# A change to a kernel

A Trainium2 kernel in raw Bass. Each change is traced through the code before it is run; then its result is given, and at the end why.

## The inputs

From the reference program:

~~~python
kernel_name = 'mk_adj_ffn_d2_adj_r2_1b211c'
~~~

The reference program's inputs, by name, type and shape:

~~~text
x: float32 [32, 256, 256]
adj: int32 [32, 256, 256]
L0_gnn_Wq: float32 [256, 256]
L0_gnn_bq: float32 [256]
L0_gnn_Wk: float32 [256, 256]
L0_gnn_bk: float32 [256]
L0_gnn_Wv: float32 [256, 256]
L0_gnn_bv: float32 [256]
L0_gnn_Wo: float32 [256, 256]
L0_gnn_bo: float32 [256]
L0_ffn_W_f: float32 [512, 256]
L0_ffn_b_f: float32 [256]
L0_ffn_W_i: float32 [512, 256]
L0_ffn_b_i: float32 [256]
L0_ffn_W_c: float32 [512, 256]
L0_ffn_b_c: float32 [256]
L0_ffn_W_o: float32 [512, 256]
L0_ffn_b_o: float32 [256]
L1_gnn_attn_w: float32 [3, 512]
L1_gnn_attn_b: float32 [3]
L1_gnn_W1: float32 [3, 256, 1024]
L1_gnn_b1: float32 [3, 1024]
L1_gnn_W2: float32 [3, 1024, 256]
L1_gnn_b2: float32 [3, 256]
L1_gnn_g1: float32 [3, 256]
L1_gnn_beta1: float32 [3, 256]
L1_gnn_g2: float32 [3, 256]
L1_gnn_beta2: float32 [3, 256]
L1_ffn_weight: float32 [256, 256]
~~~

## The kernel

This version passes the check below. Parts that the changes do not touch are left out, as marked.

~~~python
from contextlib import ExitStack
import concourse.bass as bass
from concourse import mybir
F32 = mybir.dt.float32
BF16 = mybir.dt.bfloat16
I32 = mybir.dt.int32
ALU = mybir.AluOpType
ACT = mybir.ActivationFunctionType
AX = mybir.AxisListType
P = 128
B, N, D = 32, 256, 256
NT = N // P
KC = D // P
H, HD = 8, 32
HG = P // HD
L = 3
FF = 4 * D
MC = FF // P
# ... lines 19 to 25 left out
def after(eng, sem, value):
    if isinstance(value, int) and value <= 0:
        return
    eng.wait_ge(sem, value)
def alone(eng, sem, value, passed):
    eng.wait_ge(sem, value)
    eng.sem_inc(passed, 1)
# ... lines 33 to 50 left out
def attention_phase(nc, t, a):
    with ExitStack() as ctx:
# ... lines 53 to 56 left out
        def sem(name):
            return ctx.enter_context(nc.semaphore("a_" + name))
# ... lines 59 to 78 left out
        weights_in, rows_in, bqs_done = sem("weights_in"), sem("rows_in"), sem("bqs_done")
        x_in, adj_in = sem("x_in"), sem("adj_in")
        selfadj_done, mask_done = sem("selfadj_done"), sem("mask_done")
        stats1_done, mv1_done, veps1_done, rstd1_done, xn_done = (
            sem(n) for n in ("stats1_done", "mv1_done", "veps1_done", "rstd1_done", "xn_done"))
        stats2_done, mv2_done, veps2_done, rstd2_done, xn2_done = (
            sem(n) for n in ("stats2_done", "mv2_done", "veps2_done", "rstd2_done", "xn2_done"))
        xnT_ps, xnT_done, xn2T_ps, xn2T_done = sem("xnT_ps"), sem("xnT_done"), sem("xn2T_ps"), sem("xn2T_done")
        q_ps, k_ps, v_ps = sem("q_ps"), sem("k_ps"), sem("v_ps")
        q_done, k_done, v_done = sem("q_done"), sem("k_done"), sem("v_done")
        scores_ps, max_done, probs_done = sem("scores_ps"), sem("max_done"), sem("probs_done")
        turned_ps, even_done, odd_done = sem("turned_ps"), sem("even_done"), sem("odd_done")
        heads_ps, rden_done, heads_done = sem("heads_ps"), sem("rden_done"), sem("heads_done")
        proj_ps, gated_done, x_done = sem("proj_ps"), sem("gated_done"), sem("x_done")
        passed = sem("passed")
        with nc.Block() as block:
            @block.sync
            def _(sp):
# ... lines 97 to 104 left out
                with nc.allow_non_contiguous_dma(reason="bias columns"):
                    sp.dma_start(bq_col[:, :], a["L0_gnn_bq"].rearrange("(c p) -> p c", p=P)).then_inc(rows_in, 16)
                    sp.dma_start(bk_col[:, :], a["L0_gnn_bk"].rearrange("(c p) -> p c", p=P)).then_inc(rows_in, 16)
                sp.dma_start(bv_row[:, :], a["L0_gnn_bv"].partition_broadcast(P)).then_inc(rows_in, 16)
                sp.dma_start(bo_row[:, :], a["L0_gnn_bo"].partition_broadcast(P)).then_inc(rows_in, 16)
                with sp.Fori(1, B) as b:
                    load(b)
            @block.gpsimd
            def _(pool):
                def rsqrt1(b):
                    pool.wait_ge(mv1_done, b + 1)
                    pool.tensor_tensor(veps1[:, :, 0], mv1[:, :, 1], t.eps[:, :], ALU.add).then_inc(veps1_done, 1)
                    pool.wait_ge(veps1_done, b + 1)
                    pool.tensor_tensor(rstd1[:, :, 0], veps1[:, :, 0], t.power[:, :], ALU.pow).then_inc(rstd1_done, 1)
                def rsqrt2(b):
                    pool.wait_ge(mv2_done, b + 1)
                    pool.tensor_tensor(veps2[:, :, 0], mv2[:, :, 1], t.eps[:, :], ALU.add).then_inc(veps2_done, 1)
                    pool.wait_ge(veps2_done, b + 1)
                    pool.tensor_tensor(rstd2[:, :, 0], veps2[:, :, 0], t.power[:, :], ALU.pow).then_inc(rstd2_done, 1)
                rsqrt1(0)
                with pool.Fori(0, B - 1) as b:
                    rsqrt1(b + 1)
# ... lines 127 to 129 left out
            def _(act):
# ... lines 131 to 171 left out
                with act.Fori(1, B - 1) as b:
# ... lines 173 to 175 left out
            def _(dve):
                def masks(b):
# ... lines 178 to 181 left out
                    for it in range(NT):
                        own, rest = slice(it * P, (it + 1) * P), slice((1 - it) * P, (2 - it) * P)
                        dve.tensor_tensor(selfadj[:, it, own], adj[:, it, own], t.ident[:, :], ALU.add)
# ... lines 185 to 198 left out
                def norm1(b):
                    dve.wait_ge(rstd1_done, b + 1)
                    after(dve, xnT_ps, b)
                    for it in range(NT):
                        last = dve.tensor_scalar(xn[:, it, :], t.x[:, b, it, :], mv1[:, it, 0:1], rstd1[:, it, :],
                                                 ALU.subtract, ALU.mult)
                    last.then_inc(xn_done, 1)
                def v_out(b):
                    dve.wait_ge(v_ps, b + 1)
                    for it in range(NT):
                        last = dve.tensor_tensor(v[:, it, :], v_bank[:, it * D:(it + 1) * D], bv_row[:, :], ALU.add)
                    last.then_inc(v_done, 1)
                def largest(b, h):
                    dve.wait_ge(scores_ps, b * H + h + 1)
                    dve.tensor_reduce(nmax[:, h, :], score_bank[h % 2][:, :].rearrange("p (t k) -> p t k", t=NT), AX.X,
                                      ALU.max, negate=True).then_inc(max_done, 1)
# ... lines 215 to 224 left out
                def residual(b):
                    dve.wait_ge(proj_ps, b + 1)
                    after(dve, xn2T_ps, b)
                    for it in range(NT):
                        last = dve.tensor_tensor(gated[:, it, :], head_bank[:, it * D:(it + 1) * D], bo_row[:, :], ALU.add)
                    last.then_inc(gated_done, 1)
                    dve.wait_ge(gated_done, b + 1)
                    dve.scalar_tensor_tensor(out=t.x[:, b, :, :], in0=gated[:, :, :], scalar=0.0, in1=t.x[:, b, :, :],
                                             op0=ALU.max, op1=ALU.add).then_inc(x_done, 1)
                    alone(dve, x_done, b + 1, passed)
                    for it in range(NT):
                        last = dve.bn_stats(stats2[:, it, :], t.x[:, b, it, :])
                    last.then_inc(stats2_done, 1)
                    alone(dve, stats2_done, b + 1, passed)
                    for it in range(NT):
                        last = dve.bn_aggr(mv2[:, it, :], stats2[:, it, :])
                    last.then_inc(mv2_done, 1)
                def norm2(b):
                    dve.wait_ge(rstd2_done, b + 1)
                    for it in range(NT):
                        last = dve.tensor_scalar(xn2[:, it, :], t.x[:, b, it, :], mv2[:, it, 0:1], rstd2[:, it, :],
                                                 ALU.subtract, ALU.mult)
                    last.then_inc(xn2_done, 1)
# ... lines 248 to 250 left out
                def graph(b, has_prev, has_next):
                    largest(b, 0)
                    largest(b, 1)
                    if has_prev:
                        norm2(b - 1)
                    largest(b, 2)
                    odd_out(b, 1)
                    largest(b, 3)
# ... lines 259 to 262 left out
                    largest(b, 4)
                    odd_out(b, 3)
                    largest(b, 5)
                    heads_out(b, 0)
                    if has_next:
                        norm1(b + 1)
                    largest(b, 6)
                    odd_out(b, 5)
                    largest(b, 7)
# ... lines 272 to 275 left out
                    residual(b)
# ... lines 277 to 279 left out
                norm1(0)
# ... lines 281 to 285 left out
                with dve.Fori(1, B - 1) as b:
                    graph(b, True, True)
                graph(B - 1, True, False)
                norm2(B - 1)
                xn2T_out(B - 1)
            @block.tensor
            def _(pe):
# ... lines 293 to 302 left out
                def turn_xn2(b):
                    pe.wait_ge(xn2_done, b + 1)
                    pe.wait_ge(k_done, min(b + 2, B) if isinstance(b, int) else b + 2)
# ... lines 306 to 322 left out
                def scores(b, h):
                    if h == 0:
                        pe.wait_ge(q_done, b + 1)
                        pe.wait_ge(k_done, b + 1)
                        pe.wait_ge(mask_done, b + 1)
                    after(pe, probs_done, b * H + h - 1)
                    o, c, bank = HD * (h % HG), h // HG, score_bank[h % 2]
                    pe.matmul(bank[:, :], t.identb[:, :], mask[:, :], start=True, stop=False, skip_group_check=True)
                    for it in range(NT):
                        last = pe.matmul(bank[:, it * N:(it + 1) * N], qT[o:o + HD, c, it * P:(it + 1) * P],
                                         kT[o:o + HD, c, :], start=False, stop=True, skip_group_check=True)
                    last.then_inc(scores_ps, 1)
                def turn_probs(b, h):
                    pe.wait_ge(probs_done, b * H + h + 1)
                    after(pe, odd_done if h % 2 else even_done, b * (H // 2) + h // 2)
                    for kt in range(NT):
                        for it in range(NT):
                            last = pe.transpose(turn_bank[h % 2][:, kt * N + it * P:kt * N + (it + 1) * P],
                                                probs[h % 2][:, it, kt * P:(kt + 1) * P], t.ident[:, :])
                    last.then_inc(turned_ps, 1)
# ... lines 343 to 366 left out
                def graph(b, has_prev, has_next):
                    scores(b, 0)
                    scores(b, 1)
                    turn_probs(b, 0)
                    scores(b, 2)
                    turn_probs(b, 1)
                    scores(b, 3)
                    if has_prev:
                        turn_xn2(b - 1)
                    turn_probs(b, 2)
                    scores(b, 4)
                    turn_probs(b, 3)
                    scores(b, 5)
                    weigh(b, 0)
                    turn_probs(b, 4)
                    scores(b, 6)
                    turn_probs(b, 5)
                    scores(b, 7)
                    if has_next:
                        turn_xn(b + 1)
                    turn_probs(b, 6)
                    turn_probs(b, 7)
# ... lines 389 to 399 left out
                with pe.Fori(1, B - 1) as b:
# ... lines 401 to 403 left out
def lstm_phase(nc, t, a, hidden):
    with ExitStack() as ctx:
        def sb(name, shape, dt=F32):
            return ctx.enter_context(nc.sbuf_tensor("l_" + name, shape, dt))
        def sem(name):
            return ctx.enter_context(nc.semaphore("l_" + name))
# ... lines 410 to 418 left out
        weights_in = sem("weights_in")
        xt_done, xt_free, hT_done = sem("xt_done"), sem("xt_free"), sem("hT_done")
        gates_ps, fi_done, cand_done, og_done, tanh_done = (
            sem(n) for n in ("gates_ps", "fi_done", "cand_done", "og_done", "tanh_done"))
        fresh_done, cell_done, h_done = sem("fresh_done"), sem("cell_done"), sem("h_done")
        stored = [sem("stored0"), sem("stored1")]
# ... lines 425 to 427 left out
        with nc.Block() as block:
            @block.sync
            def _(sp):
                for g, n in enumerate(names):
# ... lines 432 to 434 left out
                    for j in range(Q):
# ... lines 436 to 438 left out
                        sp.dma_start(bias[part, g, :], b[j * HQ:(j + 1) * HQ].partition_broadcast(B)).then_inc(weights_in, 16)
                with sp.Fori(0, N // STEPS) as s:
                    for half in range(2):
                        sp.wait_ge(h_done, s * STEPS + (half + 1) * SEG)
# ... lines 443 to 448 left out
            def _(pool):
                with pool.Fori(0, N // 2) as s:
# ... lines 451 to 454 left out
            def _(pe):
                def step(n, u):
# ... lines 457 to 465 left out
                    pe.wait_ge(hT_done, n + 1)
# ... lines 467 to 474 left out
                with pe.Fori(0, N // STEPS) as s:
# ... lines 476 to 478 left out
            def _(act):
# ... lines 480 to 487 left out
                with act.Fori(0, N // STEPS) as s:
# ... lines 489 to 491 left out
            def _(dve):
                def step(s, u):
# ... lines 494 to 500 left out
                    dve.tensor_tensor(cell[:, :], kept[:, :], fresh[:, :], ALU.add).then_inc(cell_done, 1)
# ... lines 502 to 505 left out
                    dve.tensor_tensor(hs[half][:, u % SEG, :], og[:, :], tanh_c[:, :], ALU.mult).then_inc(h_done, 1)
                    dve.wait_ge(h_done, n + 1)
                    dve.transpose(hT[:, :, :], hs[half][:, u % SEG, :]).then_inc(hT_done, 1)
                dve.memset(cell[:, :], 0.0).then_inc(cell_done, 1)
                dve.memset(hT[:, :, :], 0.0).then_inc(hT_done, 1)
                with dve.Fori(0, N // STEPS) as s:
                    for u in range(STEPS):
                        step(s, u)
def nodes_phase(nc, t, a, hidden):
    with ExitStack() as ctx:
        def sb(name, shape, dt=F32):
            return ctx.enter_context(nc.sbuf_tensor("n_" + name, shape, dt))
        def sem(name):
            return ctx.enter_context(nc.semaphore("n_" + name))
# ... lines 520 to 524 left out
        aw_in, product_done = sem("aw_in"), sem("product_done")
        hs_in, x_done, stats_done, mv_done, veps_done, rstd_done, norm_done = (
            [sem(f"{n}{i}") for i in range(2)]
            for n in ("hs_in", "x_done", "stats_done", "mv_done", "veps_done", "rstd_done", "norm_done"))
        passed = sem("passed")
        with nc.Block() as block:
            @block.sync
            def _(sp):
                sp.dma_start(aw[:, :, :], a["L1_gnn_attn_w"][0].rearrange("(s d) -> s d", s=2).partition_broadcast(P)
                             ).then_inc(aw_in, 16)
                with sp.Fori(0, B // 2) as g:
# ... lines 536 to 540 left out
            def _(pool):
                with pool.Fori(0, B // 2) as g:
                    for i in range(2):
                        b = g * 2 + i
                        pool.wait_ge(hs_in[i], g * 16 + 16)
                        pool.tensor_tensor(t.x[:, b, :, :], t.x[:, b, :, :], hs[i][:, :, :], ALU.add).then_inc(x_done[i], 1)
                    for i in range(2):
                        pool.wait_ge(mv_done[i], g + 1)
                        pool.tensor_tensor(veps[i][:, :, 0], mv[i][:, :, 1], t.eps[:, :], ALU.add).then_inc(veps_done[i], 1)
# ... lines 550 to 552 left out
            def _(dve):
                dve.wait_ge(aw_in, 16)
                with dve.Fori(0, B // 2) as g:
# ... lines 556 to 578 left out
def gnn_phase(nc, t, a):
    with ExitStack() as ctx:
# ... lines 581 to 584 left out
        def sem(name):
            return ctx.enter_context(nc.semaphore("g_" + name))
        w1, w2 = sb("w1", [P, KC, FF]), sb("w2", [P, MC, D])
        aw = sb("aw", [P, 2, D])
        g1_row, beta1_row, b2_row, g2_row, beta2_row = (
            sb(n, [P, D]) for n in ("g1_row", "beta1_row", "b2_row", "g2_row", "beta2_row"))
        g1_col, beta1_col, b1_col, ab_col = sb("g1_col", [P, KC]), sb("beta1_col", [P, KC]), sb("b1_col", [P, MC]), sb("ab_col", [P, 1])
        diag = sb("diag", [P, NT, P])
        own, top, lead = sb("own", [P, NT]), sb("top", [P, NT]), sb("lead", [P, NT])
        most, shift, shift2 = sb("most", [P, NT]), sb("shift", [P, NT]), sb("shift2", [P, NT])
        probs = sb("probs", [P, NT, N])
        total, rtotal = sb("total", [P, NT]), sb("rtotal", [P, NT])
        probsT = sb("probsT", [P, NT, N])
        r1, h, hT = sb("r1", [P, NT, D]), sb("h", [P, NT, D]), sb("hT", [P, KC, N])
        steep = r1
        act1 = sb("act1", [P, MC, N])
        r2 = sb("r2", [P, NT, D])
        product = sb("product", [P, D])
        stats1, mv1, veps1, rstd1 = (sb(n, [P, NT, w]) for n, w in (("stats1", 6), ("mv1", 2), ("veps1", 1), ("rstd1", 1)))
        stats2, mv2, veps2, rstd2 = (sb(n, [P, NT, w]) for n, w in (("stats2", 6), ("mv2", 2), ("veps2", 1), ("rstd2", 1)))
# ... lines 605 to 631 stand in the diff
            def _(sp):
                for l in range(L):
                    after(sp, h_done, l * B)
                    after(sp, hT_done, l * B)
                    row = lambda name, dst, done: sp.dma_start(dst[:, :], a[name][l].partition_broadcast(P)).then_inc(done, 16)
                    row("L1_gnn_g1", g1_row, att_in)
                    row("L1_gnn_beta1", beta1_row, att_in)
                    row("L1_gnn_b2", b2_row, att_in)
                    with nc.allow_non_contiguous_dma(reason="columns"):
                        sp.dma_start(g1_col[:, :], a["L1_gnn_g1"][l].rearrange("(c p) -> p c", p=P)).then_inc(att_in, 16)
# ... lines 642 to 660 stand in the diff
                    pool.wait_ge(veps1_done, n + 1)
# ... lines 662 to 689 stand in the diff
                    pool.wait_ge(scaled_done, n + 1)
# ... lines 691 to 704 stand in the diff
                    n = l * B + b
                    act.wait_ge(shift_done, n + 1)
                    after(act, turned_ps, n)
                    after(act, hT_ps, n)
                    after(act, h_done, n)
                    for it in range(NT):
                        act.activation(probs[:, it, :], score_bank[:, it * N:(it + 1) * N], ACT.Exp, bias=shift[:, it:it + 1])
                        last = act.activation(steep[:, it, :], score_bank[:, it * N:(it + 1) * N], ACT.Exp,
                                              bias=shift2[:, it:it + 1], scale=0.2)
# ... lines 714 to 720 stand in the diff
                        for i in range(2):
# ... lines 722 to 734 stand in the diff
                    after(dve, scores_ps, n)
                    for it in range(NT):
                        last = dve.tensor_scalar(diag[:, it, :], t.ident[:, :], pair[:, it, 1:2], None, ALU.mult)
# ... lines 738 to 743 stand in the diff
                    dve.wait_ge(top_done, n + 1)
                    dve.wait_ge(own_done, n + 1)
                    dve.tensor_tensor(lead[:, :], top[:, :], own[:, :], ALU.add).then_inc(lead_done, 1)
                    dve.wait_ge(lead_done, n + 1)
                    dve.scalar_tensor_tensor(out=most[:, :], in0=lead[:, :], scalar=0.2, in1=lead[:, :], op0=ALU.mult,
                                             op1=ALU.max).then_inc(most_done, 1)
                    dve.wait_ge(most_done, n + 1)
                    after(dve, exp_done, n)
# ... lines 752 to 757 stand in the diff
                                                        in1=steep[:, it, :], op0=ALU.mult, op1=ALU.max,
                                                        accum_out=total[:, it:it + 1])
# ... lines 760 to 768 stand in the diff
                    after(dve, h_done, n)
                    for it in range(NT):
                        last = dve.scalar_tensor_tensor(out=r1[:, it, :], in0=agg_bank[:, it * D:(it + 1) * D],
                                                        scalar=rtotal[:, it:it + 1], in1=t.nodes[:, b, it, :],
                                                        op0=ALU.mult, op1=ALU.add)
                    last.then_inc(r1_done, 1)
                    alone(dve, r1_done, n + 1, passed)
                    for it in range(NT):
                        last = dve.bn_stats(stats1[:, it, :], r1[:, it, :])
                    last.then_inc(stats1_done, 1)
# ... lines 779 to 782 left out
                    dve.wait_ge(rstd1_done, n + 1)
# ... lines 784 to 786 left out
                    last.then_inc(norm1_done, 1)
                    dve.wait_ge(hT_ps, n + 1)
                    after(dve, hidden_ps, n * NB)
                    for c in range(KC):
                        last = dve.tensor_scalar(hT[:, c, :], turn_bank[:, c * N:(c + 1) * N], g1_col[:, c:c + 1],
                                                 beta1_col[:, c:c + 1], ALU.mult, ALU.add)
                    last.then_inc(hT_done, 1)
                def feed(l, b):
                    n = l * B + b
                    dve.wait_ge(ff_ps, n + 1)
                    dve.wait_ge(h_done, n + 1)
                    after(dve, nodes_done, n)
                    dve.tensor_tensor(r2[:, :, :], ff_bank[:, :].rearrange("p (t d) -> p t d", t=NT), h[:, :, :],
                                      ALU.add).then_inc(r2_done, 1)
                    alone(dve, r2_done, n + 1, passed)
                    for it in range(NT):
                        last = dve.bn_stats(stats2[:, it, :], r2[:, it, :])
                    last.then_inc(stats2_done, 1)
                    alone(dve, stats2_done, n + 1, passed)
# ... lines 806 to 818 stand in the diff
                        if k == 0:
                            dve.wait_ge(pair_done, B + n)
                        ins = dve.scalar_tensor_tensor(out=product[:, :], in0=t.nodes[:, b, it, :], scalar=1.0,
# ... lines 822 to 832 stand in the diff
                    n = l * B + b
                    pe.wait_ge(diag_done, n + 1)
                    after(pe, exp_done, n)
                    pe.matmul(score_bank[:, :], t.identb[:, :], t.gmask[:, b, :], start=True, stop=False,
                              skip_group_check=True)
                    for it in range(NT):
                        for jt in range(NT):
                            last = pe.matmul(score_bank[:, it * N + jt * P:it * N + (jt + 1) * P], t.ones[:, :],
                                             diag[:, jt, :], start=False, stop=True, skip_group_check=True)
                    last.then_inc(scores_ps, 1)
                def turn_probs(l, b):
                    n = l * B + b
                    pe.wait_ge(probs_done, n + 1)
                    after(pe, hT_done, n)
                    for jt in range(NT):
                        for it in range(NT):
                            last = pe.transpose(turn_bank[:, jt * N + it * P:jt * N + (it + 1) * P],
                                                probs[:, it, jt * P:(jt + 1) * P], t.ident[:, :])
                    last.then_inc(turned_ps, 1)
                def aggregate(l, b):
                    n = l * B + b
                    pe.wait_ge(turned_done, n + 1)
                    after(pe, r1_done, n)
                    for it in range(NT):
                        for jt in range(NT):
                            last = pe.matmul(agg_bank[:, it * D:(it + 1) * D], probsT[:, jt, it * P:(it + 1) * P],
                                             t.nodes[:, b, jt, :], start=(jt == 0), stop=(jt == NT - 1))
                    last.then_inc(agg_ps, 1)
                def turn_h(l, b):
                    n = l * B + b
                    pe.wait_ge(norm1_done, n + 1)
                    pe.wait_ge(turned_done, n + 1)
                    for c in range(KC):
                        for it in range(NT):
                            last = pe.transpose(turn_bank[:, c * N + it * P:c * N + (it + 1) * P],
                                                r1[:, it, c * P:(c + 1) * P], t.ident[:, :])
                    last.then_inc(hT_ps, 1)
                def up(l, b, banks):
# ... lines 871 to 877 stand in the diff
                            m = 2 * q + i
                            for c in range(KC):
                                last = pe.matmul(hidden_bank[q][:, i * N:(i + 1) * N], w1[:, c, m * P:(m + 1) * P],
                                                 hT[:, c, :], start=(c == 0), stop=(c == KC - 1))
                        last.then_inc(hidden_ps, 1)
                def down(l, b, banks):
                    n = l * B + b
                    if banks[0] == 0:
                        after(pe, r2_done, n)
                    for q in banks:
                        pe.wait_ge(gelu_done, n * NB + q + 1)
                        for i in range(2):
                            m = 2 * q + i
                            for it in range(NT):
                                last = pe.matmul(ff_bank[:, it * D:(it + 1) * D], act1[:, m, it * P:(it + 1) * P],
                                                 w2[:, m, :], start=(m == 0 and it == 0), stop=(m == MC - 1),
# ... lines 894 to 918 stand in the diff
    EXPONENT, HALF = 0x7F800000, 0x00400000
    U32 = mybir.dt.uint32
    with ExitStack() as ctx:
        def sb(name, shape, dt=F32):
            return ctx.enter_context(nc.sbuf_tensor("q_" + name, shape, dt))
        def sem(name):
            return ctx.enter_context(nc.semaphore("q_" + name))
        weight, wstep, wsum = (sb(n, [P, KC, D]) for n in ("weight", "wstep", "wsum"))
        wq = sb("wq", [P, KC, D], BF16)
        most, mosts, tops = sb("most", [P, 2]), sb("mosts", [P, B]), sb("tops", [P, 2])
# ... lines 929 to 937 left out
        weight_in, most_done, tops_done, math_done, wq_done, wchain = (
            sem(n) for n in ("weight_in", "most_done", "tops_done", "math_done", "wq_done", "wchain"))
        (x_done, stats_done, mv_done, veps_done, rstd_done, norm_done, scaled_done, val_done, power_done, step_done,
         sum_done, xq_done, turned_ps, turned_done, out_ps, res_done, stored) = ([sem(f"{n}{i}") for i in range(2)] for n in (
# ... lines 942 to 944 left out
        passed = sem("passed")
        with nc.Block() as block:
            @block.sync
            def _(sp):
                sp.dma_start(weight[:, :, :], a["L1_ffn_weight"].rearrange("(c p) n -> p c n", p=P)).then_inc(weight_in, 16)
                with sp.Fori(0, G) as g:
# ... lines 951 to 956 left out
            def _(pool):
                with pool.Fori(0, G) as g:
                    for i in range(2):
                        b = g * 2 + i
                        pool.tensor_tensor(t.x[:, b, :, :], t.x[:, b, :, :], t.nodes[:, b, :, :], ALU.add).then_inc(x_done[i], 1)
                    for i in range(2):
                        pool.wait_ge(mv_done[i], g + 1)
                        pool.tensor_tensor(veps[i][:, :, 0], mv[i][:, :, 1], t.eps[:, :], ALU.add).then_inc(veps_done[i], 1)
# ... lines 965 to 968 left out
                with pool.Fori(0, G) as g:
                    for i in range(2):
                        pool.wait_ge(step_done[i], g + 1)
                        pool.tensor_tensor(total[i][:, :, :], val[i][:, :, :], step_of[i][:, :, :], ALU.add).then_inc(sum_done[i], 1)
# ... lines 973 to 976 left out
            def _(act):
                with act.Fori(0, G) as g:
# ... lines 979 to 983 left out
            def _(pe):
                pe.wait_ge(wq_done, 1)
                with pe.Fori(0, G) as g:
# ... lines 987 to 1002 left out
            def _(dve):
                with dve.Fori(0, G) as g:
# ... lines 1005 to 1048 left out
                dve.tensor_tensor(wsum[:, :, :], weight[:, :, :], wstep[:, :, :], ALU.add).then_inc(wchain, 1)
# ... lines 1050 to 1064 left out
                def result(g, i):
                    dve.wait_ge(out_ps[i], g + 1)
                    dve.wait_ge(stored[i], g * 16)
                    dve.scalar_tensor_tensor(out=res[i][:, :, :], in0=out_bank[i][:, :].rearrange("p (t d) -> p t d", t=NT),
                                             scalar=oscale[:, 0:1], in1=t.x[:, g * 2 + i, :, :], op0=ALU.mult,
                                             op1=ALU.add).then_inc(res_done[i], 1)
                with dve.Fori(0, G) as g:
# ... lines 1072 to 1096 left out
_INS = ['x', 'adj', 'L0_gnn_Wq', 'L0_gnn_bq', 'L0_gnn_Wk', 'L0_gnn_bk', 'L0_gnn_Wv', 'L0_gnn_bv', 'L0_gnn_Wo',
        'L0_gnn_bo', 'L0_ffn_W_f', 'L0_ffn_b_f', 'L0_ffn_W_i', 'L0_ffn_b_i', 'L0_ffn_W_c', 'L0_ffn_b_c',
        'L0_ffn_W_o', 'L0_ffn_b_o', 'L1_gnn_attn_w', 'L1_gnn_attn_b', 'L1_gnn_W1', 'L1_gnn_b1', 'L1_gnn_W2',
        'L1_gnn_b2', 'L1_gnn_g1', 'L1_gnn_beta1', 'L1_gnn_g2', 'L1_gnn_beta2', 'L1_ffn_weight']
# ... lines 1101 to 1115 left out
~~~

## The check

Each version is built for the chip and then run in the instruction-level simulator with its race detector on. The run must end, and the outputs must be finite and agree with the reference within bounds. A version can fail by a data race, a semaphore race, a deadlock, NaN or inf, wrong values, a read of memory that it has not written, or a refusal by the build. The simulator fills memory that was never written with NaN and refuses most reads of bytes that still belong to an earlier tile.

## Change 1, to the kernel above

~~~diff
--- before.py
+++ after.py
@@ -605,27 +605,31 @@
         score_bank, turn_bank, agg_bank, ff_bank = ps("S"), ps("T"), ps("A"), ps("F")
         hidden_bank = [ps(f"H{q}") for q in range(MC // 2)]
         NB = MC // 2
-        att_in, ffn_in = sem("att_in"), sem("ffn_in")
-        ATT_IN, FFN_IN = 6 * 16, 6 * 16
+        att_in, net_in, finish_in = sem("att_in"), sem("net_in"), sem("finish_in")
+        ATT_IN, NET_IN, FINISH_IN = 6 * 16, 3 * 16, 3 * 16
         pair_done, nodes_done = sem("pair_done"), sem("nodes_done")
         (diag_done, scores_ps, own_done, top_done, lead_done, most_done, shift_done, exp_done, probs_done,
          rtotal_done, turned_ps, turned_done, agg_ps, r1_done, stats1_done, mv1_done, veps1_done, rstd1_done,
-         norm1_done, hg_done, hb_done, h_done, hT_ps, hT_done, hidden_ps, gelu_done, ff_ps, r2_done, stats2_done,
+         norm1_done, hg_done, h_done, hT_ps, hT_done, hidden_ps, gelu_done, ff_ps, r2_done, stats2_done,
          mv2_done, veps2_done, rstd2_done, norm2_done, scaled_done, product_done) = (sem(n) for n in (
             "diag_done", "scores_ps", "own_done", "top_done", "lead_done", "most_done", "shift_done", "exp_done",
             "probs_done", "rtotal_done", "turned_ps", "turned_done", "agg_ps", "r1_done", "stats1_done", "mv1_done",
-            "veps1_done", "rstd1_done", "norm1_done", "hg_done", "hb_done", "h_done", "hT_ps", "hT_done",
+            "veps1_done", "rstd1_done", "norm1_done", "hg_done", "h_done", "hT_ps", "hT_done",
             "hidden_ps", "gelu_done", "ff_ps", "r2_done", "stats2_done", "mv2_done", "veps2_done", "rstd2_done",
             "norm2_done", "scaled_done", "product_done"))
-        def walk(eng, attend, both, feed):
-            attend(0, 0)
+        rows_done = sem("rows_done")
+        def walk(eng, start, body, end):
+            start((0, 0))
+            body((0, 1), (0, 0), None)
             with eng.Fori(0, L - 1) as l:
-                with eng.Fori(0, B - 1) as b:
-                    both(l, b, l, b + 1)
-                both(l, B - 1, l + 1, 0)
-            with eng.Fori(0, B - 1) as b:
-                both(L - 1, b, L - 1, b + 1)
-            feed(L - 1, B - 1)
+                with eng.Fori(1, B - 1) as b:
+                    body((l, b + 1), (l, b), (l, b - 1))
+                body((l + 1, 0), (l, B - 1), (l, B - 2))
+                body((l + 1, 1), (l + 1, 0), (l, B - 1))
+            with eng.Fori(1, B - 1) as b:
+                body((L - 1, b + 1), (L - 1, b), (L - 1, b - 1))
+            body(None, (L - 1, B - 1), (L - 1, B - 2))
+            end((L - 1, B - 1))
         passed = sem("passed")
         with nc.Block() as block:
             @block.sync
@@ -642,19 +646,19 @@
                         sp.dma_start(beta1_col[:, :], a["L1_gnn_beta1"][l].rearrange("(c p) -> p c", p=P)).then_inc(att_in, 16)
                         sp.dma_start(ab_col[:, :], a["L1_gnn_attn_b"][l:l + 1].partition_broadcast(P)).then_inc(att_in, 16)
                     after(sp, ff_ps, l * B)
+                    sp.dma_start(w1[:, :, :], a["L1_gnn_W1"][l].rearrange("(c p) n -> p c n", p=P)).then_inc(net_in, 16)
+                    sp.dma_start(w2[:, :, :], a["L1_gnn_W2"][l].rearrange("(c p) n -> p c n", p=P)).then_inc(net_in, 16)
+                    with nc.allow_non_contiguous_dma(reason="columns"):
+                        sp.dma_start(b1_col[:, :], a["L1_gnn_b1"][l].rearrange("(c p) -> p c", p=P)).then_inc(net_in, 16)
                     after(sp, nodes_done, l * B)
                     sp.wait_ge(pair_done, (l + 1) * B)
-                    sp.dma_start(w1[:, :, :], a["L1_gnn_W1"][l].rearrange("(c p) n -> p c n", p=P)).then_inc(ffn_in, 16)
-                    sp.dma_start(w2[:, :, :], a["L1_gnn_W2"][l].rearrange("(c p) n -> p c n", p=P)).then_inc(ffn_in, 16)
-                    with nc.allow_non_contiguous_dma(reason="columns"):
-                        sp.dma_start(b1_col[:, :], a["L1_gnn_b1"][l].rearrange("(c p) -> p c", p=P)).then_inc(ffn_in, 16)
-                    row("L1_gnn_g2", g2_row, ffn_in)
-                    row("L1_gnn_beta2", beta2_row, ffn_in)
+                    row("L1_gnn_g2", g2_row, finish_in)
+                    row("L1_gnn_beta2", beta2_row, finish_in)
                     sp.dma_start(aw[:, :, :], a["L1_gnn_attn_w"][min(l + 1, L - 1)].rearrange("(s d) -> s d", s=2
-                                 ).partition_broadcast(P)).then_inc(ffn_in, 16)
+                                 ).partition_broadcast(P)).then_inc(finish_in, 16)
             @block.gpsimd
             def _(pool):
-                def attend(l, b):
+                def rsqrt1(l, b):
                     n = l * B + b
                     pool.wait_ge(mv1_done, n + 1)
                     pool.tensor_tensor(veps1[:, :, 0], mv1[:, :, 1], t.eps[:, :], ALU.add).then_inc(veps1_done, 1)
@@ -662,28 +666,27 @@
                     pool.tensor_tensor(rstd1[:, :, 0], veps1[:, :, 0], t.power[:, :], ALU.pow).then_inc(rstd1_done, 1)
                 def residual(l, b):
                     n = l * B + b
+                    if isinstance(b, int) and b == 0:
+                        pool.wait_ge(att_in, (l + 1) * ATT_IN)
+                        pool.tensor_tensor(beta1_row[:, :], beta1_row[:, :], b2_row[:, :], ALU.add).then_inc(rows_done, 1)
                     pool.wait_ge(norm1_done, n + 1)
-                    pool.wait_ge(att_in, (l + 1) * ATT_IN)
                     after(pool, r2_done, n)
                     for it in range(NT):
                         last = pool.tensor_tensor(h[:, it, :], r1[:, it, :], g1_row[:, :], ALU.mult)
                     last.then_inc(hg_done, 1)
                     pool.wait_ge(hg_done, n + 1)
+                    pool.wait_ge(rows_done, l + 1)
                     for it in range(NT):
                         last = pool.tensor_tensor(h[:, it, :], h[:, it, :], beta1_row[:, :], ALU.add)
-                    last.then_inc(hb_done, 1)
-                    pool.wait_ge(hb_done, n + 1)
-                    for it in range(NT):
-                        last = pool.tensor_tensor(h[:, it, :], h[:, it, :], b2_row[:, :], ALU.add)
                     last.then_inc(h_done, 1)
-                def feed(l, b):
+                def finish(l, b):
                     n = l * B + b
                     pool.wait_ge(mv2_done, n + 1)
                     pool.tensor_tensor(veps2[:, :, 0], mv2[:, :, 1], t.eps[:, :], ALU.add).then_inc(veps2_done, 1)
                     pool.wait_ge(veps2_done, n + 1)
                     pool.tensor_tensor(rstd2[:, :, 0], veps2[:, :, 0], t.power[:, :], ALU.pow).then_inc(rstd2_done, 1)
                     pool.wait_ge(norm2_done, n + 1)
-                    pool.wait_ge(ffn_in, (l + 1) * FFN_IN)
+                    pool.wait_ge(finish_in, (l + 1) * FINISH_IN)
                     for it in range(NT):
                         last = pool.tensor_tensor(r2[:, it, :], r2[:, it, :], g2_row[:, :], ALU.mult)
                     last.then_inc(scaled_done, 1)
@@ -691,14 +694,13 @@
                     for it in range(NT):
                         last = pool.tensor_tensor(t.nodes[:, b, it, :], r2[:, it, :], beta2_row[:, :], ALU.add)
                     last.then_inc(nodes_done, 1)
-                def first(l, b):
-                    attend(l, b)
-                    residual(l, b)
-                def both(l, b, l1, b1):
-                    attend(l1, b1)
-                    residual(l1, b1)
-                    feed(l, b)
-                walk(pool, first, both, feed)
+                def body(ahead, now, behind):
+                    residual(*now)
+                    if behind:
+                        finish(*behind)
+                    if ahead:
+                        rsqrt1(*ahead)
+                walk(pool, lambda at: rsqrt1(*at), body, lambda at: finish(*at))
             @block.scalar
             def _(act):
                 def attend(l, b):
@@ -714,7 +716,7 @@
                     last.then_inc(exp_done, 1)
                 def feed(l, b):
                     n = l * B + b
-                    act.wait_ge(ffn_in, (l + 1) * FFN_IN)
+                    act.wait_ge(net_in, (l + 1) * NET_IN)
                     after(act, ff_ps, n)
                     for q in range(NB):
                         act.wait_ge(hidden_ps, n * NB + q + 1)
@@ -722,13 +724,14 @@
                             last = act.activation(act1[:, 2 * q + i, :], hidden_bank[q][:, i * N:(i + 1) * N], ACT.Gelu,
                                                   bias=b1_col[:, 2 * q + i:2 * q + i + 1])
                         last.then_inc(gelu_done, 1)
-                def both(l, b, l1, b1):
-                    attend(l1, b1)
-                    feed(l, b)
-                walk(act, attend, both, feed)
+                def body(ahead, now, behind):
+                    if ahead:
+                        attend(*ahead)
+                    feed(*now)
+                walk(act, lambda at: attend(*at), body, lambda at: None)
             @block.vector
             def _(dve):
-                def attend(l, b):
+                def as_neighbour(l, b):
                     n = l * B + b
                     pair = t.pair[:, b, :, :]
                     dve.wait_ge(pair_done, n + 1)
@@ -738,6 +741,8 @@
                     last.then_inc(diag_done, 1)
                     dve.wait_ge(att_in, (l + 1) * ATT_IN)
                     dve.tensor_scalar(own[:, :], pair[:, :, 0], ab_col[:, 0:1], None, ALU.add).then_inc(own_done, 1)
+                def largest(l, b):
+                    n = l * B + b
                     dve.wait_ge(scores_ps, n + 1)
                     dve.tensor_reduce(top[:, :], score_bank[:, :].rearrange("p (t k) -> p t k", t=NT), AX.X,
                                       ALU.max).then_inc(top_done, 1)
@@ -752,6 +757,8 @@
                     dve.tensor_tensor(shift[:, :], own[:, :], most[:, :], ALU.subtract)
                     dve.scalar_tensor_tensor(out=shift2[:, :], in0=own[:, :], scalar=0.2, in1=most[:, :], op0=ALU.mult,
                                              op1=ALU.subtract).then_inc(shift_done, 1)
+                def larger(l, b):
+                    n = l * B + b
                     dve.wait_ge(exp_done, n + 1)
                     for it in range(NT):
                         last = dve.scalar_tensor_tensor(out=probs[:, it, :], in0=probs[:, it, :], scalar=1.0,
@@ -760,9 +767,13 @@
                     last.then_inc(probs_done, 1)
                     dve.wait_ge(probs_done, n + 1)
                     dve.reciprocal(rtotal[:, :], total[:, :]).then_inc(rtotal_done, 1)
+                def turned(l, b):
+                    n = l * B + b
                     dve.wait_ge(turned_ps, n + 1)
                     after(dve, agg_ps, n)
                     dve.tensor_copy(probsT[:, :, :], turn_bank[:, :]).then_inc(turned_done, 1)
+                def norm1(l, b):
+                    n = l * B + b
                     dve.wait_ge(agg_ps, n + 1)
                     dve.wait_ge(rtotal_done, n + 1)
                     after(dve, hT_ps, n)
@@ -806,13 +817,17 @@
                     for it in range(NT):
                         last = dve.bn_aggr(mv2[:, it, :], stats2[:, it, :])
                     last.then_inc(mv2_done, 1)
+                def norm2(l, b):
+                    n = l * B + b
                     dve.wait_ge(rstd2_done, n + 1)
                     for it in range(NT):
                         last = dve.tensor_scalar(r2[:, it, :], r2[:, it, :], mv2[:, it, 0:1], rstd2[:, it, :],
                                                  ALU.subtract, ALU.mult)
                     last.then_inc(norm2_done, 1)
+                def next_pair(l, b):
+                    n = l * B + b
                     dve.wait_ge(nodes_done, n + 1)
-                    dve.wait_ge(ffn_in, (l + 1) * FFN_IN)
+                    dve.wait_ge(finish_in, (l + 1) * FINISH_IN)
                     for k in range(2 * NT):
                         it, s = k // 2, k % 2
                         dve.wait_ge(product_done, n * (2 * NT - 1) + k) if k < 2 * NT - 1 else dve.wait_ge(product_done, (n + 1) * (2 * NT - 1))
@@ -822,11 +837,31 @@
                                                        in1=aw[:, s, :], op0=ALU.mult, op1=ALU.mult,
                                                        accum_out=t.pair[:, b, it, s:s + 1])
                         ins.then_inc(product_done if k < 2 * NT - 1 else pair_done, 1)
-                def both(l, b, l1, b1):
-                    attend(l1, b1)
-                    feed(l, b)
+                def start(at):
+                    as_neighbour(*at)
+                    largest(*at)
+                    larger(*at)
+                    turned(*at)
+                    norm1(*at)
+                def body(ahead, now, behind):
+                    if ahead:
+                        as_neighbour(*ahead)
+                        largest(*ahead)
+                    if behind:
+                        norm2(*behind)
+                    if ahead:
+                        larger(*ahead)
+                    if behind:
+                        next_pair(*behind)
+                    if ahead:
+                        turned(*ahead)
+                        norm1(*ahead)
+                    feed(*now)
+                def end(at):
+                    norm2(*at)
+                    next_pair(*at)
                 dve.sem_inc(pair_done, B)
-                walk(dve, attend, both, feed)
+                walk(dve, start, body, end)
             @block.tensor
             def _(pe):
                 def scores(l, b):
@@ -871,7 +906,7 @@
                     n = l * B + b
                     if banks[0] == 0:
                         pe.wait_ge(hT_done, n + 1)
-                        pe.wait_ge(ffn_in, (l + 1) * FFN_IN)
+                        pe.wait_ge(net_in, (l + 1) * NET_IN)
                         after(pe, gelu_done, n * NB)
                     for q in banks:
                         for i in range(2):
@@ -894,25 +929,26 @@
                                                  skip_group_check=True)
                         if q == NB - 1:
                             last.then_inc(ff_ps, 1)
-                def attend(l, b):
-                    scores(l, b)
-                    turn_probs(l, b)
-                    aggregate(l, b)
-                    turn_h(l, b)
-                def feed(l, b):
-                    up(l, b, range(NB))
-                    down(l, b, range(NB))
-                def both(l, b, l1, b1):
-                    up(l, b, [0])
-                    scores(l1, b1)
-                    up(l, b, [1, 2, 3])
-                    turn_probs(l1, b1)
-                    down(l, b, [0])
-                    aggregate(l1, b1)
-                    down(l, b, [1, 2])
-                    turn_h(l1, b1)
-                    down(l, b, [3])
-                walk(pe, attend, both, feed)
+                def start(at):
+                    scores(*at)
+                    turn_probs(*at)
+                    aggregate(*at)
+                    turn_h(*at)
+                def body(ahead, now, behind):
+                    up(*now, [0])
+                    if ahead:
+                        scores(*ahead)
+                    up(*now, [1, 2, 3])
+                    if ahead:
+                        turn_probs(*ahead)
+                    down(*now, [0])
+                    if ahead:
+                        aggregate(*ahead)
+                    down(*now, [1, 2])
+                    if ahead:
+                        turn_h(*ahead)
+                    down(*now, [3])
+                walk(pe, start, body, lambda at: None)
 def last_phase(nc, t, a, out):
     STEP = float(2 ** 20)
     LEAST = 1.5 * 2 ** 14
~~~

### Trace

1. The hunks, in order.
 - `ffn_in` splits into `net_in` (3*16) and `finish_in` (3*16). `hb_done` goes and `rows_done` comes. `walk` becomes a three-place pipeline (`ahead`, `now`, `behind`).
 - SP loads `w1`, `w2`, `b1_col` before the waits on `nodes_done` and `pair_done`; `g2_row`, `beta2_row`, `aw` stay after them.
 - Pool gets `rsqrt1`, `residual`, `finish`; `beta1_row` absorbs `b2_row` once per layer; the `b2_row` pass over `h` is gone.
 - ACT waits on `net_in`; its `body` is `attend(ahead)`, `feed(now)`.
 - DVE is split into `as_neighbour`, `largest`, `larger`, `turned`, `norm1`, `feed`, `norm2`, `next_pair`.
 - PE keeps its order but waits on `net_in`.

2. Does `walk` cover every graph once? The prologue gives start (0,0), then ahead (0,1), now (0,0). For l=0 the loop b=1..30 has ahead 2..31, now 1..30, behind 0..29. Then come ahead (1,0), now (0,31), behind (0,30), and ahead (1,1), now (1,0), behind (0,31). For l=1, b=1 starts with ahead (1,2), now (1,1), behind (1,0), with no gap. The last layer ends at now (2,31), behind (2,30), then `end((2,31))`. Pool, ACT, DVE and PE share this walk, and each stage's n runs 0..95 in order.

3. Are the new sem lists matched? `hb_done` leaves both the tuple and the names, at the same position. `rows_done` is created separately. The group counts are three DMAs on `net_in` (w1, w2, b1_col) and three on `finish_in` (g2, beta2, aw), so 48 each is right; `att_in` still has six.

4. Can the early `w1`, `w2`, `b1_col` loads overwrite live data? They follow `after(sp, ff_ps, l * B)`. At l=1 that is 32 increments, the last from `down(0,31,[3])`. That matmul follows every `up` on the PE queue, and the Trainium skill's TensorE page states that matmuls complete in program order. Each `down` waited for `gelu_done`, so ACT's reads of `b1_col` are over too. The next `up(1,0)` waits for `net_in` >= 96. Later `net_in` increments need `ff_ps` 64, which follows all waits for 96 by PE and ACT, so counts from two layers do not mix.

5. Can `g2_row`, `beta2_row` or `aw` be overwritten early? `nodes_done` l*B covers the Pool reads in `finish`. `pair_done` (l+1)*B covers `next_pair`: at l=1 it wants 64, that is the initial 32 plus 32 `next_pair` calls. `finish(1,0)` waits for `finish_in` 96 in the body with ahead (1,2), while the last of the 64 comes one body earlier, from `next_pair(0,31)`. There is no cycle.

6. Is the in-place `beta1_row` sum sound? For `now` with b the integer 0, at (0,0) and (l+1,0), Pool waits for `att_in` and adds. Every `now` with b=0 is such a literal, so the sum is made exactly once per layer. `pool.wait_ge(rows_done, l + 1)` precedes the read, so even with Pool's unsynchronised cores the RAW is ordered. The next load of all three rows waits for `h_done` (l+1)*32, after every read. `h` becomes r1*g1 + (beta1+b2), the same sum with different fp32 rounding. The `hT` path takes `beta1_col`, which stays without b2, as needed.

7. Does delayed `residual` leave `r1` unprotected? `steep = r1`. ACT `attend(ahead=n)` has `after(act, h_done, n)`, met by `residual(n-1)`, Pool's first work in the same body. That residual needs `norm1_done` n (previous body) and `r2_done` n-1 from `feed(behind)`, also previous. DVE's own write in `norm1(ahead)` also waits for `h_done` n. PE's reads are covered by `hT_ps` n. Pool's multiply has completed under `hg_done` before `h_done`. Closed at n=1, n=33 and n=95 alike.

8. Is `h` or `r2` reused too early? `residual(n)` has `after(pool, r2_done, n)`, so `feed(n-1)` has read `h`. `feed(n)` writes `r2` only after `nodes_done` n, meaning `finish(n-1)` has read it. `mv2` is rewritten in `feed(n)` behind its wait for `nodes_done` n, which `finish(n-1)` raises after its wait for `norm2_done`, and Pool's read of it precedes `rstd2_done`, which `norm2` waited for. Pool rewrites `rstd2` only after its earlier wait on `norm2_done`.

9. Does a body deadlock? Take ahead=n+1, now=n, behind=n-1. PE issues `up(n,[0])`, then `scores(n+1)` after `diag_done`. DVE runs `largest`, releasing ACT's exp, then `norm2(n-1)`, whose `rstd2_done` comes from Pool after `residual(n)`. ACT's exp releases `larger`; `next_pair` waits for `nodes_done`, which needs `norm2_done` and `finish_in`. Pool then reaches `rsqrt1(n+1)`. PE transposes probs, `down(n,[0])` needs gelu from ACT's `feed(n)`, and `aggregate` needs `turned`. `norm1` gets `rstd1_done` from `rsqrt1`, and `turn_h` follows `down(n,[1,2])`, which needs no later DVE step. `feed(n)` gets `ff_ps` from `down(n,[3])` and `h_done` from Pool. Everything advances.

10. What about the layer boundary, ahead (1,0)? `as_neighbour(1,0)` waits for `att_in` 192. SP issues those loads after `h_done` 32 and `hT_done` 32. `h_done` 32 comes from `residual(0,31)`, the `now` of this very body. Had Pool put it after `rsqrt1(ahead)`, a cycle would exist; `residual(*now)` is first. `hT_done` 32 came one body earlier. SP must first pass iteration 0, whose `pair_done` 32 is the initial `sem_inc`.

11. Are nodes and pairs ready for the next layer? `as_neighbour(1,0)` wants `pair_done` 33, met by `next_pair(0,0)`, long done; (1,1) wants 34. `aggregate(1,0)` reads nodes after `turned_done`, which DVE raises after its `nodes_done` waits. `next_pair(n)` overwrites `pair[b]` after its DVE readers, with `pair_done` >= B+n ordering successive `product` writes.

12. PSUM: `turn_h` waits for `turned_done`, `turn_probs` for `hT_done` n, `aggregate` for `r1_done` n, `down` for `r2_done` n, `up` for `gelu_done`, `scores` for `exp_done`. `hT` is rewritten after `hidden_ps` n*NB, met by `up(now,[1,2,3])`, which needs no later DVE step. No new operand places Pool on PSUM.

13. The weighing: no fault was met. The riskiest new access is ACT's write of `steep` over `r1` while Pool's postponed `residual` may still read it, closed by `after(act, h_done, n)`. Next is the boundary wait on `att_in`, closed by Pool's order. The version is expected to pass, with small remaining doubt for the changed rounding and omitted lines.

Verdict before the run: it passes the check (chance of passing: 90 in 100).

### Result

The version passed the check.

## Why change 1 passed

A near version deadlocked:

~~~text
DeadlockException: Deadlock detected!
simulate(): machine quiescent with 6 timeline(s) still parked — deadlock:
  Core 0: DVE waits for PE, PE waits for SP, SP waits for PL, PL waits for DVE.
  The program has branches, so an instruction said to be still to come may never run.
  Core 0: DVE is stuck at I-3227 (TensorReduce, kernel.py:747): g_scores_ps (Sem178) is 33 and must be >= 34. PE I-3647 (Matmult, kernel.py:875) adds 1 on each pass of its loop, and PE is stuck in that loop at I-3815; 3 more instructions would add to it.
[cut]
~~~

From that version to this one (the hunks that bear on the fault; 3 others are left out):

~~~diff
--- before.py
+++ after.py
@@ -606,6 +606,6 @@
         hidden_bank = [ps(f"H{q}") for q in range(MC // 2)]
         NB = MC // 2
-        att_in, ffn_in = sem("att_in"), sem("ffn_in")
-        ATT_IN, FFN_IN = 6 * 16, 6 * 16
+        att_in, net_in, finish_in = sem("att_in"), sem("net_in"), sem("finish_in")
+        ATT_IN, NET_IN, FINISH_IN = 6 * 16, 3 * 16, 3 * 16
         pair_done, nodes_done = sem("pair_done"), sem("nodes_done")
         (diag_done, scores_ps, own_done, top_done, lead_done, most_done, shift_done, exp_done, probs_done,
@@ -647,14 +647,14 @@
                         sp.dma_start(ab_col[:, :], a["L1_gnn_attn_b"][l:l + 1].partition_broadcast(P)).then_inc(att_in, 16)
                     after(sp, ff_ps, l * B)
+                    sp.dma_start(w1[:, :, :], a["L1_gnn_W1"][l].rearrange("(c p) n -> p c n", p=P)).then_inc(net_in, 16)
+                    sp.dma_start(w2[:, :, :], a["L1_gnn_W2"][l].rearrange("(c p) n -> p c n", p=P)).then_inc(net_in, 16)
+                    with nc.allow_non_contiguous_dma(reason="columns"):
+                        sp.dma_start(b1_col[:, :], a["L1_gnn_b1"][l].rearrange("(c p) -> p c", p=P)).then_inc(net_in, 16)
                     after(sp, nodes_done, l * B)
                     sp.wait_ge(pair_done, (l + 1) * B)
-                    sp.dma_start(w1[:, :, :], a["L1_gnn_W1"][l].rearrange("(c p) n -> p c n", p=P)).then_inc(ffn_in, 16)
-                    sp.dma_start(w2[:, :, :], a["L1_gnn_W2"][l].rearrange("(c p) n -> p c n", p=P)).then_inc(ffn_in, 16)
-                    with nc.allow_non_contiguous_dma(reason="columns"):
-                        sp.dma_start(b1_col[:, :], a["L1_gnn_b1"][l].rearrange("(c p) -> p c", p=P)).then_inc(ffn_in, 16)
-                    row("L1_gnn_g2", g2_row, ffn_in)
-                    row("L1_gnn_beta2", beta2_row, ffn_in)
+                    row("L1_gnn_g2", g2_row, finish_in)
+                    row("L1_gnn_beta2", beta2_row, finish_in)
                     sp.dma_start(aw[:, :, :], a["L1_gnn_attn_w"][min(l + 1, L - 1)].rearrange("(s d) -> s d", s=2
-                                 ).partition_broadcast(P)).then_inc(ffn_in, 16)
+                                 ).partition_broadcast(P)).then_inc(finish_in, 16)
             @block.gpsimd
             def _(pool):
@@ -907,5 +907,5 @@
                     if banks[0] == 0:
                         pe.wait_ge(hT_done, n + 1)
-                        pe.wait_ge(ffn_in, (l + 1) * FFN_IN)
+                        pe.wait_ge(net_in, (l + 1) * NET_IN)
                         after(pe, gelu_done, n * NB)
                     for q in banks:
~~~

The new pipeline delays `finish(0,31)` to the body with ahead (1,1), now (1,0), behind (0,31). There PE issues `up(1,0,[0])` before `scores(1,1)`, while DVE runs `largest(1,1)` before `norm2(0,31)`. So the weights for `up(1,0)` must not depend on `nodes_done` 32. They do not: w1, w2 and b1_col load after `after(sp, ff_ps, l * B)`. That count of 32 comes from `down(0,31,[3])`, one body earlier, and PE waits on the separate `net_in`.

The near version put all six loads behind `after(sp, nodes_done, l * B)` and `sp.wait_ge(pair_done, (l + 1) * B)`. PE then waited for `ffn_in` 192. SP, very likely at `nodes_done` 32, waited for Pool's `finish(0,31)`. Pool waited for `norm2(0,31)`, and DVE stood at `largest(1,1)`. The message agrees: "g_scores_ps (Sem178) is 33 and must be >= 34", which is n = 33, with the ring DVE, PE, SP, PL, DVE. The message names the ring; the exact wait inside SP and Pool follows from the code.

The deciding rule comes from the code: a load must not wait for a stage that needs later PE work queued behind that load's first reader.

On a chip. No chip run of this version is shown, and a pass in the simulator leaves that open.

The trace in hindsight. The forecast was right. Step 4 decided most of it: it places the early weight loads after `ff_ps` 32 and before the wait for `net_in` 96, and shows the overwrite safe. It treats them as an overwrite risk, though; that the move out from behind `nodes_done` also breaks a cycle is not said. Step 9 ends "Everything advances" for a general body without `net_in`, and step 10 takes ahead (1,0), not the body with ahead (1,1) where the near version stopped. Step 13 ranks `steep` over `r1` as riskiest and the wait on `att_in` next, so the liveness risk of the weight loads went unnamed. The pass settles its doubts on rounding and omitted lines for the checker only.

To carry over. When a pipeline is deepened so that a stage runs a body later, take the layer boundary and follow each reload's waits to the delayed stage. Check that this stage needs no work queued behind the reload's first reader; a reload grouped under one semaphore inherits the latest wait of the group.
